# A change to a kernel

A Trainium2 kernel in Tile for eight cores. Each change is traced through the code before it is run; then its result is given, and at the end why.

## The inputs

From the reference program:

~~~python
kernel_name = 'mk_decoder_preln_d1_seqx_r4_80fc40'
~~~

The reference program's inputs, by name, type and shape, before any split over the cores:

~~~text
x: bfloat16 [8, 256, 512]
ctx_512: bfloat16 [8, 256, 128]
L0_attn_Wq: bfloat16 [512, 512]
L0_attn_Wkv: bfloat16 [512, 256]
L0_attn_Wo: bfloat16 [512, 512]
L0_attn_bo: bfloat16 [512]
L0_ffn_gate_w: bfloat16 [32, 512]
L0_ffn_gate_bias: bfloat16 [32]
L0_ffn_w1: bfloat16 [32, 512, 256]
L0_ffn_w2: bfloat16 [32, 256, 512]
L0_ffn_w3: bfloat16 [32, 512, 256]
L0_ffn_shared_gate: bfloat16 [512, 512]
L0_ffn_shared_up: bfloat16 [512, 512]
L0_ffn_shared_down: bfloat16 [512, 512]
~~~

## The kernel

This version passes the check below. Parts that the changes do not touch are left out, as marked.

~~~python
from contextlib import ExitStack
import ml_dtypes
import numpy as np
import concourse.bass as bass
from concourse import mybir
from concourse.libnrt import ArmIdentity
from concourse.replica_groups import crosses_d2d, dma_engine_bitmask_d2d
F32 = mybir.dt.float32
F16 = mybir.dt.float16
BF = mybir.dt.bfloat16
I32 = mybir.dt.int32
AF = mybir.ActivationFunctionType
ALU = mybir.AluOpType
AX = mybir.AxisListType
ET = mybir.EngineType
ALL8 = [list(range(8))]
MESH = ("core_a", "core_b", "hbm")
EPS = 1e-5
WARM = 36
MAXREC = 5000.0
ALLGOOD = int(np.float32(128 * 100).view(np.int32))
UN = [(0, 0), (0, 1), (1, 0), (1, 1)]
PREV = {5: (0, 0), 6: (0, 1), 7: (0, 2), 10: (0, 3), 13: (1, 0), 15: (1, 1)}
LOGIT = {9: (0, 0), 11: (0, 1), 12: (0, 2), 14: (0, 3)}
def input_shard_spec():
    return {
        "x": (MESH, None, None),
        "ctx_512": (MESH, None, None),
        "L0_ffn_w1": (MESH, None, None),
        "L0_ffn_w2": (MESH, None, None),
        "L0_ffn_w3": (MESH, None, None),
    }
# ... lines 33 to 45 left out
def _masked_distance():
    p = np.arange(128)[:, None, None]
    q = p + 128 * np.arange(2)[None, :, None]
    k = (64 + (64 + np.arange(192)) % 192)[None, None, :]
    d = np.abs(q - k)
    return np.where(d <= 64, -1e9, -d).astype(np.float32).reshape(128, -1)
def _const16():
# ... lines 53 to 55 left out
    iota256 = np.tile(np.concatenate([2 * p, 2 * p + 1])[None, :], (128, 1))
    c = np.arange(16)[None, :]
    tok = 2 * p[:, None] + 256 * (c // 2) + c % 2 - 2047
    iota16 = np.tile(np.arange(16)[None, :], (128, 1))
    iota8 = np.tile(np.arange(8)[None, :] - 64, (128, 1))
# ... lines 61 to 71 left out
def kernel(tc, ins, outs):
# ... lines 73 to 77 left out
    cf_np = np.concatenate([np.eye(128), np.tile(1e-30 * np.arange(1, 33)[None, :], (128, 1)),
                            np.tile((2.0 ** -0.5) ** np.arange(1, 17)[None, :], (128, 1)),
                            np.tile(2048.0 - 128.0 * (np.arange(16) // 2) - 1024.0 * (np.arange(16) % 2), (128, 1))], 1).astype(np.float32)
# ... lines 81 to 86 left out
    dxa = nc.dram_tensor("x3_all", [8, 128, 2, 512], F16)
    dob = nc.dram_tensor("slots_all", [2049, 256], BF)
    with tc.sbuf_pool(name="sb", bufs=1) as sb, tc.sbuf_pool(name="wk", bufs=2) as wk, \
# ... lines 90 to 92 left out
        def S(shape, dt, name, pool=sb, **kw):
            return pool.tile(shape, dt, name=name, **kw)
        def P1(dt=F32, shape=None):
            ncnt[0] += 1
            return ps.tile(shape or [128, 512], dt, name=f"s1_{ncnt[0]}", tag="s1", bufs=4)
        def P2(dt=F32, shape=None):
            ncnt[0] += 1
            return ps2.tile(shape or [128, 2, 512], dt, name=f"s2_{ncnt[0]}", tag="s2", bufs=2)
        mm = nc.tensor.matmul
        V, A, G = nc.vector, nc.scalar, nc.gpsimd
# ... lines 103 to 149 left out
        def cc(i):
            return c16[:, offs[i][0]:offs[i][1]]
# ... lines 152 to 170 left out
        def rstd_of(var, n, name):
            ve = S([128, n], F32, name + "_ve")
            V.tensor_scalar(out=ve[:], in0=var, scalar1=EPS, scalar2=None, op0=ALU.add)
            r = S([128, n], F32, name + "_r")
            G.tensor_tensor(out=r[:], in0=ve[:], in1=neghalf[:, 0:n], op=ALU.pow)
            return r
        def warm(n, wide=True):
            w = P1()
            if not wide:
                for _ in range(n):
                    mm(w[:, 0:128], lhsT=one16[:], rhs=one16[:], start=True, stop=True)
                return
            for _ in range(n // 4):
                mm(w[:], lhsT=one16[:], rhs=one16[:].unsqueeze(1).to_broadcast([128, 4, 128]), start=True, stop=True)
            for _ in range(n % 4):
                mm(w[:, 0:128], lhsT=one16[:], rhs=one16[:], start=True, stop=True)
        LV = slice(64, 256)
# ... lines 188 to 223 left out
        def kproj(h):
            kp = P1(F32, [128, 2, 256])
            for g in range(2):
                for k in range(4):
                    mm(kp[:, g, 0:192], lhsT=wkr[:, k, 2 * h + g].rearrange("p r d -> p (r d)"), rhs=xT[:, k, LV], start=k == 0, stop=k == 3)
            return kp
        def kcopy(h, kp):
            V.tensor_copy(out=kT[:, 2 * h:2 * h + 2, 0:128], in_=kp[:, :, 64:192])
            V.tensor_copy(out=kT[:, 2 * h:2 * h + 2, 128:256], in_=kp[:, :, 0:128])
        def qproj(h):
            qp = P1()
            for g in range(2):
                for k in range(4):
                    mm(qp[:, g * 256:g * 256 + 192], lhsT=wq[:, k, (2 * h + g) * 128:(2 * h + g + 1) * 128], rhs=xT[:, k, LV],
                       start=k == 0, stop=k == 3)
            return qp
        def qscale(h, qp):
            V.tensor_tensor(out=qT[:, 2 * h:2 * h + 2, LV], in0=qp[:].rearrange("p (g n) -> p g n", g=2)[:, :, 0:192],
                            in1=bc2[:, :, LV].to_broadcast([128, 2, 192]), op=ALU.mult)
# ... lines 243 to 256 left out
        on = S([128, 2, 512], F16, "on", tag="t2b")
# ... lines 258 to 265 left out
        before = S([128, 8], BF, "before")
# ... lines 267 to 283 left out
        def sa_mask(gp, jp):
            pe = pts[gp, jp]
            V.tensor_tensor(out=pe[:], in0=pe[:], in1=ali[:, gp, jp], op=ALU.mult)
        tks = {}
        def ctx_keys(h):
            tk = tks[h] = P1(BF, [128, 4, 256])
            for gg in range(4):
                g = 4 * h + gg
                for kc in range(2):
                    nc.tensor.transpose(tk[:, gg, kc * 128:(kc + 1) * 128], ctxr[:, kc, g].rearrange("p r d -> p (r d)"), idb[:])
# ... lines 294 to 299 left out
        def av(a, gp):
            o = avo[a, gp] = P1(F32, [128, 8, 33])
            for gl in range(2):
                g = 2 * gp + gl
                if a == 0:
                    for c in range(2):
                        mm(o[0:64, gl * 4:gl * 4 + 4, :], lhsT=one16[:, 0:64],
                           rhs=va[:, c, g, :].unsqueeze(1).to_broadcast([128, 4, 33]), start=c == 0, stop=c == 1)
                for j in range(4):
                    pe = pts[gp, j // 2]
                    for s, pp in (((0, hi),), ((1, lo), (2, hi)))[a]:
                        mm(o[pp, gl * 4 + j, :], lhsT=pe[:, j % 2, gl, s, :], rhs=va[:, s + 1, g, :], start=True, stop=True)
        def av_out(a, gp):
            o = avo[a, gp]
            r = rec1[:, a, gp * 8:gp * 8 + 8]
            V.reciprocal(out=r, in_=o[:, :, 32])
            V.tensor_tensor(out=on[:, a, gp * 256:(gp + 1) * 256].rearrange("p (h d) -> p h d", d=32),
                            in0=o[:, :, 0:32], in1=r.unsqueeze(2).to_broadcast([128, 8, 32]), op=ALU.mult)
        wps, q2ps = {}, {}
        def proj_x(a, alloc=P1):
            wp = wps[a] = alloc()
            mm(wp[:], lhsT=idb[:], rhs=x_sb[:, a, :], start=True, stop=False)
            mm(wp[:], lhsT=one16[:], rhs=bo[:], start=False, stop=False)
        def proj_t(a):
            tp = P1(F16, [128, 4, 128])
            for k in range(4):
                nc.tensor.transpose(tp[:, k, :], on[:, a, k * 128:(k + 1) * 128], id16e[:])
            return lambda eng: eng(out=oT[:, a], in_=tp[:])
        def proj_w(a, ks=range(4)):
            for k in ks:
                mm(wps[a][:], lhsT=oT[:, a, k, :], rhs=wo[:, k, :], start=False, stop=k == 3)
# ... lines 331 to 360 left out
        def ln2_lo(a, h):
            cs = slice(256 * h, 256 * h + 256)
            hs = slice(16 * h, 16 * h + 16)
            V.tensor_tensor(out=hl[:, a, hs, 1, :], in0=qn[:, a, cs].rearrange("p (h d) -> p h d", d=16), in1=hl[:, a, hs, 0, :],
                            op=ALU.subtract)
        def q2(a, h, copy=V.tensor_copy):
            tq = P1(F16, [128, 4, 128])
            for i in range(4):
                g = 4 * h + i
                nc.tensor.transpose(tq[:, i, :], hl[:, a, 4 * g:4 * g + 4].rearrange("p h t d -> p (h t d)"), id16e[:])
            copy(out=q2T[:, a, 4 * h:4 * h + 4], in_=tq[:])
# ... lines 372 to 383 left out
        def gate_consts():
            tg = P1(BF, [128, 4, 32])
            for k in range(4):
                nc.tensor.transpose(tg[:, k, :], gw[:, k * 128:(k + 1) * 128], idb[0:32, 0:32])
            V.tensor_copy(out=gwT[:], in_=tg[:])
            V.tensor_scalar(out=gwF[:], in0=gwT[:], scalar1=0.5, scalar2=None, op0=ALU.mult)
            V.tensor_scalar(out=gbf[:], in0=gb16[:], scalar1=0.5, scalar2=None, op0=ALU.add)
        def gate_sums():
            tc_ = P1(F32, [128, 32])
            for k in range(4):
                mm(tc_[:], lhsT=one16[:], rhs=gwT[:, k, :], start=k == 0, stop=k == 3)
            V.tensor_scalar(out=csg[:], in0=tc_[:], scalar1=0.5, scalar2=None, op0=ALU.mult)
# ... lines 396 to 409 left out
        def avs(u):
            a, gp, jp = u // 8, (u % 8) // 2, u % 2
            if jp == 0:
                avps[a, gp] = P1(F32, [128, 2, 4, 17])
            t = avps[a, gp]
            for gl in range(2):
                for jj in range(2):
                    for kc in range(2):
                        mm(t[:, gl, 2 * jp + jj, :], lhsT=sps[u][:, jj, gl, kc, :], rhs=vc[:, kc, 2 * gp + gl, :],
                           start=kc == 0, stop=kc == 1)
        def fin(a, gp):
            t = avps[a, gp]
            r = rec2[:, a, 8 * gp:8 * gp + 8]
            V.reciprocal(out=r, in_=t[:, :, :, 16].rearrange("p g h -> p (g h)"))
            tmp = S([128, 8, 16], F32, "xtmp", wk)
            V.tensor_tensor(out=tmp[:], in0=t[:, :, :, 0:16].rearrange("p g h d -> p (g h) d"),
                            in1=r.unsqueeze(2).to_broadcast([128, 8, 16]), op=ALU.mult)
            sl = slice(gp * 128, gp * 128 + 128)
            V.tensor_tensor(out=x2[:, a, sl], in0=tmp[:].rearrange("p h d -> p (h d)"), in1=x1[:, a, sl], op=ALU.add)
            V.bn_stats(out=st3[:, a, gp, :], in_=x2[:, a, sl])
        def xtr(a, gp, copy=V.tensor_copy):
            tx = P1(F32, [128, 128])
            nc.tensor.transpose(tx[:], x2[:, a, gp * 128:gp * 128 + 128], idf)
            copy(out=x2T[:, a, gp], in_=tx[:])
        def logits(a, gp):
            if gp == 0:
                lgs[a] = P1(F32, [128, 32])
            mm(lgs[a][:], lhsT=x2T[:, a, gp, :], rhs=gwF[:, gp, :], start=gp == 0, stop=gp == 3)
        def stats3(a):
            V.bn_aggr(out=mv3[:, a, :], in_=st3[:, a])
            r3s[a] = rstd_of(mv3[:, a, 1:2], 1, f"ln3{a}")
        def nm3(a):
            nm = r3s["nm"] = S([128, 1], F32, "nm3")
            V.scalar_tensor_tensor(out=nm[:], in0=mv3[:, a, 0:1], scalar=-1.0, in1=r3s[a][:], op0=ALU.mult, op1=ALU.mult)
        def norm3(a, x3h=x3h):
            if a == 0:
                V.tensor_scalar(out=x3h[:, a, :], in0=x2[:, a, :], scalar1=mv3[:, a, 0:1], scalar2=r3s[a][:, 0:1],
                                op0=ALU.subtract, op1=ALU.mult)
            else:
                A.activation(out=x3h[:, a, :], in_=x2[:, a, :], func=AF.Identity, scale=r3s[a][:, 0:1], bias=r3s["nm"][:, 0:1])
        def htr(a):
            tp = P1(F16, [128, 4, 128])
            for k in range(4):
                nc.tensor.transpose(tp[:, k, :], x3h[:, a, k * 128:(k + 1) * 128], id16e[:])
            A.copy(out=hT[:, :, a * 128:(a + 1) * 128], in_=tp[:])
        gsc = {}
        def gate_a(a):
            u, t = S([128, 32], F32, f"gu{a}"), S([128, 32], F32, f"gth{a}")
            V.scalar_tensor_tensor(out=u[:], in0=csg[:], scalar=mv3[:, a, 0:1], in1=lgs[a][:], op0=ALU.mult, op1=ALU.subtract)
            A.activation(out=t[:], in_=u[:], func=AF.Tanh, scale=r3s[a][:, 0:1])
            e, rd = S([128, 32], F32, f"gex{a}"), S([128, 1], F32, f"grd{a}")
            V.tensor_scalar(out=rd[:], in0=r3s[a][:], scalar1=2.0, scalar2=None, op0=ALU.mult)
            A.activation(out=e[:], in_=u[:], func=AF.Exp, scale=rd[:, 0:1])
            gsc[a] = e, t
        def gate_w(a):
            e = gsc[a][0]
            yield V.tensor_scalar(out=e[:], in0=e[:], scalar1=1.0, scalar2=None, op0=ALU.add)
            yield V.reciprocal(out=scr[:, a, :], in_=e[:])
        gts = {}
        def run(*steps):
            steps = list(steps)
            while steps:
                for st in list(steps):
                    try:
                        next(st)
                    except StopIteration:
                        steps.remove(st)
        def gate_bc(a):
            scb, gs = S([128, 32], F32, f"gscb{a}"), gss[a]
            g8, gt = S([128, 4, 8], F32, f"g8{a}"), S([128, 8], F32, f"gt{a}")
            gts[a] = scb, gt
            yield V.scalar_tensor_tensor(out=scb[:], in0=gsc[a][1][:], scalar=-0.5, in1=gbf[:], op0=ALU.mult, op1=ALU.add)
            for i in range(4):
                yield V.max(out=g8[:, i, :], in_=scb[:, i * 8:i * 8 + 8])
            yield V.tensor_tensor(out=gs[:, 0:4], in0=g8[:, :, 0], in1=g8[:, :, 1], op=ALU.add)
            yield V.max(out=gt[:], in_=gs[:])
        def gate_d(a, mk=mk):
            (scb, gt), gs = gts[a], gss[a]
            sel, tv = S([128, 32], F32, f"gsel{a}"), S([128, 8], F32, f"gtv{a}")
            yield V.scalar_tensor_tensor(out=sel[:].rearrange("p (g e) -> p g e", e=8), in0=gs[:, 0:4].unsqueeze(2).to_broadcast([128, 4, 8]),
                                         scalar=gt[:, 1:2], in1=scb[:].rearrange("p (g e) -> p g e", e=8), op0=ALU.is_ge, op1=ALU.mult)
            yield V.tensor_tensor(out=sel[:], in0=sel[:], in1=cte, op=ALU.subtract)
            yield V.max(out=tv[:], in_=sel[:])
            yield V.tensor_scalar(out=mk[:, a, :], in0=sel[:], scalar1=tv[:, 3:4], scalar2=None, op0=ALU.is_ge)
# ... lines 494 to 623 left out
        av(1, 1)
        av_out(1, 0)
        ln2_stats(0)
        av_out(1, 1)
        proj_x(1)
        warm(8)
        ot1 = proj_t(1)
        ln2_q(0, 0)
        ln2_lo(0, 0)
        ln2_q(0, 1)
        ot1(A.copy)
        gate_sums()
        warm(14, False)
        q2(0, 0)
        warm(8, False)
        scores(0)
        scores(1)
        ln2_lo(0, 1)
        proj_w(1)
        q2(0, 1)
        scores(2)
        avs(0)
        ln2_stats(1)
        scores(3)
        ln2_q(1, 0)
        ln2_q(1, 1)
        avs(1)
        ln2_lo(1, 0)
        ln2_lo(1, 1)
        x2T = S([128, 2, 4, 128], F32, "x2T", tag="t4e2")
        gss = []
        for a in range(2):
            t = S([128, 8], F32, f"gs{a}")
            V.memset(t[:], -3e38)
            gss.append(t)
        for u in range(2, 16):
            if u + 2 < 16:
                scores(u + 2)
            a, gp = u // 8, (u % 8) // 2
            if u in PREV:
                xtr(*PREV[u], copy=A.copy if u == 15 else V.tensor_copy)
            if u == 4:
                q2(1, 0)
            if u == 8:
                q2(1, 1)
            if u in LOGIT:
                logits(*LOGIT[u])
            avs(u)
            if u < 14:
                warm(4 if u < 5 else 3)
            if u == 2:
                fin(0, 0)
            if u == 4:
                fin(0, 1)
            if u % 2 == 1 and u > 3:
                fin(a, gp)
            if u == 9:
                stats3(0)
            if u == 11:
                norm3(0)
        def shared_mm(dst, w, c, fs=range(4)):
            for f in fs:
                for k in range(4):
                    mm(dst[:, f, c * 128:(c + 1) * 128], lhsT=w[:, k, f * 128:(f + 1) * 128], rhs=hT[:, k, c * 128:(c + 1) * 128],
                       start=k == 0, stop=k == 3)
        def shared_sig(c):
            cs = slice(c * 128, (c + 1) * 128)
            A.activation(out=th[:, :, cs], in_=sg[:, :, cs], func=AF.Tanh, scale=0.5)
            A.copy(out=sgc[:, c], in_=sg[:, :, cs])
        def shared_su(c):
            A.activation(out=suc[:, c], in_=su[:, :, c * 128:(c + 1) * 128], func=AF.Copy, scale=0.5)
        def shared_p(c):
            V.scalar_tensor_tensor(out=th[:, :, c * 128:(c + 1) * 128], in0=th[:, :, c * 128:(c + 1) * 128], scalar=1.0, in1=sgc[:, c],
                                   op0=ALU.add, op1=ALU.mult)
        def shared_h(c):
            V.tensor_tensor(out=sT[:, :, c * 128:(c + 1) * 128], in0=th[:, :, c * 128:(c + 1) * 128], in1=suc[:, c], op=ALU.mult)
        xtr(1, 2, A.copy)
        logits(1, 0)
        logits(1, 1)
        xtr(1, 3, A.copy)
        logits(1, 2)
        stats3(1)
        gate_a(0)
        g0 = gate_bc(0)
        good = S([128, 100], F16, "good")
        V.tensor_scalar(out=good[:], in0=chk[:], scalar1=MAXREC, scalar2=None, op0=ALU.is_le)
        logits(1, 3)
        gate_a(1)
        nm3(1)
        for _ in range(5):
            next(g0)
        gps = P1(F32, [1, 100])
        mm(gps[:], lhsT=one16[:, 0:1], rhs=good[:], start=True, stop=True)
        warm(17, False)
        gjunk, gsum = S([1, 100], F32, "gjunk"), S([1, 1], F32, "gsum")
        A.activation(out=gjunk[:], in_=gps[:], func=AF.Copy, accum_out=gsum[:])
        norm3(1)
        def rest0():
            yield from g0
            yield from gate_d(0)
        run(gate_bc(1), rest0())
        run(gate_d(1))
        run(gate_w(0), gate_w(1))
        main.enter_context(tc.manual_schedule(engines={ET.Pool}))
        flag = nc.values_load(gsum[:].bitcast(I32), engines=(ET.Pool, ET.Activation, ET.PE, ET.DVE, ET.SP),
                              skip_runtime_bounds_check_because="only compared")
        with tc.If(flag != ALLGOOD, preferred_fallthrough_block=False):
            exact()
        am = S([128, 8, 2, 32], BF, "am")
        aw = S([128, 8, 2, 32], F16, "aw")
        routing = ExitStack()
        c2 = routing.enter_context(tc.collective(replica_groups=ALL8, shared_outs=[am[:], dxa[:], aw[:]], sems=3, stream="m"))
        c2.remote_dma_broadcast_einops(am[:], mk[:], remote_sem=c2.sems[0], repeat="R p a e -> S p R a e")
        c2.remote_dma_broadcast_einops(dxa[:], x3h[:], remote_sem=c2.sems[1], repeat="R p a f -> S R p a f")
        c2.wait_inc(c2.sems[0], 16, acquire=[am[:]])
        sg, su = P2(F32, [128, 4, 256]), P2(F32, [128, 4, 256])
        hT = S([128, 4, 256], F16, "hT", tag="t2a")
        th = S([128, 4, 256], BF, "th", tag="t4f")
        sT = S([128, 4, 256], BF, "sT", tag="t2d")
        wgt = S([128, 2, 32], F32, "wgt")
        ws = S([128, 2], F32, "ws")
        htr(0)
        htr(1)
        shared_mm(sg, wsg, 0, (0, 1, 2))
        sgc, suc = S([128, 2, 4, 128], BF, "sgc", tag="t4b"), S([128, 2, 4, 128], BF, "suc", tag="t4c")
        mo = S([128, 16, 4], BF, "mo")
        V.tensor_copy(out=mo[:], in_=am[:].rearrange("p r a e -> p (r a) e")[:, :, bass.ds(pidv * 4, 4)])
        V.tensor_tensor(out=wgt[:], in0=scr[:], in1=mk[:], op=ALU.mult)
        V.tensor_reduce(out=ws[:], in_=wgt[:], axis=AX.X, op=ALU.add)
        V.tensor_scalar(out=ws[:], in0=ws[:], scalar1=1e-20, scalar2=0.5, op0=ALU.add, op1=ALU.mult)
        V.reciprocal(out=ws[:], in_=ws[:])
        wg16 = S([128, 2, 32], F16, "wg16")
        V.tensor_tensor(out=wg16[:], in0=wgt[:], in1=ws[:].unsqueeze(2).to_broadcast([128, 2, 32]), op=ALU.mult)
        pe_ps = P1(F32, [128, 16, 4])
        mm(pe_ps[:], lhsT=tri, rhs=mo[:], start=True, stop=False)
        for c in range(15):
            mm(pe_ps[:, c + 1:16, :], lhsT=one16[:], rhs=mo[:, c:c + 1, :].to_broadcast([128, 15 - c, 4]),
               start=False, stop=c == 14)
        shared_mm(sg, wsg, 0, (3,))
        shared_sig(0)
        warm(2)
        halves = (slice(0, 256), slice(256, 512))
        parts = [(c, cols) for cols in halves for c in range(2)]
        accs = {}
        def acc_of(i):
            if i in accs:
                return False
            accs[i] = P1() if i < 2 else bank()
            return True
        dps = {}
        def down(c, fs=range(4)):
            if c not in dps:
                dps[c] = P1()
            for f in fs:
                mm(dps[c][:], lhsT=sT[:, f, c * 128:(c + 1) * 128], rhs=wsd[:, f, :], start=f == 0, stop=f == 3)
        def down_add(c):
            V.tensor_tensor(out=x2[:, c, :], in0=x2[:, c, :], in1=dps[c][:], op=ALU.add)
        shared_mm(su, wsu, 0)
        shared_su(0)
        shared_mm(sg, wsg, 1, (0, 1))
        posi = S([128, 16, 4], I32, "posi")
        V.scalar_tensor_tensor(out=posi[:], in0=mo[:], scalar=-1024.0, in1=pe_ps[:], op0=ALU.mult, op1=ALU.add)
        plo, phi = S([128, 16, 4], I32, "plo"), S([128, 16, 4], I32, "phi")
        V.tensor_scalar(out=phi[:], in0=posi[:], scalar1=4, scalar2=None, op0=ALU.arith_shift_right)
        V.tensor_scalar(out=plo[:], in0=posi[:], scalar1=15, scalar2=None, op0=ALU.bitwise_and)
        oa = S([128, 16, 4, 16], F16, "oa", tag="t2e")
        obt = S([128, 16, 4, 8], F16, "obt")
        obv = S([128, 2, 16, 32], F16, "obv")
        V.tensor_tensor(out=obt[:], in0=phi[:].unsqueeze(3).to_broadcast([128, 16, 4, 8]),
                        in1=iota8.unsqueeze(1).unsqueeze(1).to_broadcast([128, 16, 4, 8]), op=ALU.is_equal)
        ip = P1(F32, [128, 64])
        for q in range(2):
            cs = slice(8 * q, 8 * q + 8)
            G.tensor_tensor(out=obv[:, 0, cs], in0=obt[:, cs].rearrange("p c e j -> p c (e j)"),
                            in1=tokid[:, cs].unsqueeze(2).to_broadcast([128, 8, 32]), op=ALU.mult)
            V.tensor_tensor(out=oa[:, cs], in0=plo[:, cs].unsqueeze(3).to_broadcast([128, 8, 4, 16]),
                            in1=iota16.unsqueeze(1).unsqueeze(1).to_broadcast([128, 8, 4, 16]), op=ALU.is_equal)
        c2.remote_dma_broadcast_einops(aw[:], wg16[:], remote_sem=c2.sems[2], repeat="R p a e -> S p R a e")
        c2.wait_inc(c2.sems[1], 16, acquire=[dxa[:]])
        c2.wait_inc(c2.sems[2], 16, acquire=[aw[:]])
        routing.close()
        def slots(t):
            for c in range(16):
                mm(ip[0:64, 32 * t:32 * t + 32], lhsT=oa[:, c].rearrange("p e r -> p (e r)"), rhs=obv[:, t, c, :],
                   start=c == 0, stop=c == 15)
        def slots_im(t):
            im = S([64, 32], F16, f"im{t}")
            V.tensor_tensor(out=im[:], in0=ip[0:64, 32 * t:32 * t + 32], in1=bdiag[0:64, :], op=ALU.mult)
            return im
        def slots_mm(im):
            ip2 = P1(F32, [128, 4, 8])
            mm(ip2[:], lhsT=rsel[0:64, :], rhs=im[:], start=True, stop=True)
            return ip2
        def slots_sum(t, ip2):
            isel = S([128, 4, 8], F32, f"isel{t}")
            V.tensor_tensor(out=isel[:], in0=ip2[:], in1=dsel.unsqueeze(1).to_broadcast([128, 4, 8]), op=ALU.mult)
            V.tensor_reduce(out=isum[:, 4 * t:4 * t + 4], in_=isel[:], axis=AX.X, op=ALU.add)
        shared_p(0)
        isum = S([128, 8], F32, "isum")
        slots(0)
        slots_sum(0, slots_mm(slots_im(0)))
        shared_mm(sg, wsg, 1, (2, 3))
        shared_sig(1)
        shared_mm(su, wsu, 1)
        shared_su(1)
        gidx = S([128, 4], I32, "gidx")
        V.tensor_scalar(out=gidx[:], in0=isum[:, 0:4], scalar1=2047.0, scalar2=None, op0=ALU.add)
        xg = [S([128, 512], F16, f"xg{e}") for e in range(4)]
        for e in range(4):
            G.indirect_dma_start(out=xg[e][:], out_offset=None, in_=dxa[:].rearrange("r p a f -> (r p a) f"),
                                 in_offset=bass.IndirectOffsetOnAxis(ap=gidx[:, e:e + 1], axis=0))
        own = P1(F32, [128, 2, 32])
        mm(own[:], lhsT=tri, rhs=mk[:], start=True, stop=False)
        mm(own[:, 1, :], lhsT=one16[:], rhs=mk[:, 0, :], start=False, stop=False)
        for r in range(8):
            for a in range(2):
                mm(own[:], lhsT=before[:, r:r + 1].to_broadcast([128, 128]), rhs=am[:, r, a, :].unsqueeze(1).to_broadcast([128, 2, 32]),
                   start=False, stop=r == 7 and a == 1)
        own_v = own[:].rearrange("p a (r e) -> p a r e", e=4)[:, :, :, 0:2]
        key, kin = S([128, 2, 8, 2], F32, "key"), S([128, 2, 8, 2], F32, "kin")
        shared_h(0)
        shared_p(1)
        shared_h(1)
        down(0)
        down(1, (0, 1))
        V.scalar_tensor_tensor(out=kin[:], in0=own_v, scalar=128.0, in1=mk[:].rearrange("p a (r e) -> p a r e", e=4)[:, :, :, 0:2],
                               op0=ALU.is_lt, op1=ALU.mult)
        V.tensor_tensor(out=key[:], in0=rowk.rearrange("p (r e) -> p r e", e=2).unsqueeze(1).to_broadcast([128, 2, 8, 2]), in1=own_v,
                        op=ALU.subtract)
        wo_ = S([128, 16, 4], F16, "wo_")
        V.tensor_copy(out=wo_[:], in_=aw[:].rearrange("p r a e -> p (r a) e")[:, :, bass.ds(pidv * 4, 4)])
        V.tensor_tensor(out=obv[:, 1].rearrange("p c (e j) -> p c e j", j=8), in0=obt[:],
                        in1=wo_[:].unsqueeze(3).to_broadcast([128, 16, 4, 8]), op=ALU.mult)
        gall = S([128, 8, 4], F32, "gall")
        with tc.collective(replica_groups=ALL8, shared_outs=[gall[:]], sems=1, stream="i") as ci:
            ci.remote_dma_broadcast_einops(gall[:], isum[:, 0:4], remote_sem=ci.sems[0], repeat="R p e -> S p R e")
            ci.wait_inc(ci.sems[0], 16, acquire=[gall[:]])
        gloc = S([128, 8, 4], F32, "gloc")
        def ex_t(e):
            tp = P1(F16, [128, 4, 128])
            for k in range(4):
                nc.tensor.transpose(tp[:, k, :], xg[e][:, k * 128:(k + 1) * 128], id16)
            xgT = S([128, 4, 128], F16, f"xgT{e}")
            (A.copy if e % 2 else V.tensor_copy)(out=xgT[:], in_=tp[:])
            xgTs[e] = xgT
        xgTs = {}
        ex_t(0)
        down(1, (2, 3))
        wide.close()
        ps3 = wide.enter_context(tc.psum_pool(name="ps3", bufs=1))
        hy = [ps3.tile([128, 512], F32, name=f"s3_{i}") for i in range(4)]
        nhy = [0]
        def bank():
            nhy[0] += 1
            return hy[(nhy[0] - 1) % 4][:]
        dobv = [dob[1024 * e:1024 * e + 1024, :].rearrange("(r p) f -> r p f", p=128) for e in range(2)]
        oball = [S([128, 8, 256 if e < 2 else 512], BF, f"oball{e}") for e in range(4)]
        got = S([128, 2, 4, 256], BF, "got", tag="t4d")
        kt, grow = S([128, 2, 8], F32, "kt"), S([128, 8], I32, "grow")
        obm = [S([128, 512], BF, f"obm{e}") for e in range(4)]
        ohT = S([128, 4, 8, 256], F16, "ohT")
        tts, hps, hds, todo = {}, {}, {}, [(e, r) for e in range(4) for r in range(8)]
        def ex_u(e, i):
            hps[e, i] = bank()[:, 0:256].rearrange("p (f n) -> p f n", f=2)
            w = (w1, w3)[i]
            for f in range(2):
                for k in range(4):
                    mm(hps[e, i][:, f, :], lhsT=w[:, e, k, f * 128:(f + 1) * 128], rhs=xgTs[e][:, k, :], start=k == 0, stop=k == 3)
            if i == 0:
                tts[e] = S([128, 2, 128], F32, "tt", wk)
                A.activation(out=tts[e][:], in_=hps[e, 0], func=AF.Tanh, scale=0.5)
        def ex_g(e, i):
            hp = hps[e, i]
            if i == 0:
                V.scalar_tensor_tensor(out=tts[e][:], in0=tts[e][:], scalar=1.0, in1=hp, op0=ALU.add, op1=ALU.mult)
            else:
                hds[e] = S([128, 2, 128], BF, "hd", wk)
                V.scalar_tensor_tensor(out=hds[e][:], in0=tts[e][:], scalar=0.5, in1=hp, op0=ALU.mult, op1=ALU.mult)
        def ex_d(e):
            yp = bank()
            for f in range(2):
                mm(yp, lhsT=hds[e][:, f, :], rhs=w2[:, e, f, :], start=f == 0, stop=f == 1)
            for n, cols in enumerate(halves):
                A.activation(out=obm[e][:, cols], in_=yp[:, cols], func=AF.Copy, scale=isum[:, 4 + e:5 + e])
        def send(e, n):
            dst, pat = (dobv[e], "R p f -> S R p f") if e < 2 and n else (oball[e][:, :, halves[n]], "R p f -> S p R f")
            c3.remote_dma_broadcast_einops(dst, obm[e][:, halves[n]], remote_sem=c3.sems[2 * e + n], repeat=pat)
        def onehots(n):
            for _ in range(n):
                e, r = todo.pop(0)
                V.tensor_scalar(out=ohT[:, e, r, :], in0=iota256, scalar1=gloc[:, r, e:e + 1], scalar2=None, op0=ALU.is_equal)
        def arrive(e, n):
            c3.wait_inc(c3.sems[2 * e + n], 16, acquire=[dobv[e] if e < 2 and n else oball[e][:, :, halves[n]]])
        def comb(e, c, n):
            first = acc_of(2 * n + c)
            for r in range(8):
                mm(accs[2 * n + c][:, halves[n]], lhsT=ohT[:, e, r, c * 128:(c + 1) * 128], rhs=oball[e][:, r, halves[n]],
                   start=first and r == 0, stop=e == 3 and r == 7)
        fo = S([128, 2, 512], BF, "fo")
        fin_ = S([128, 8, 2, 512], BF, "fall", tag="big")
        def done(i):
            c, cols = parts[i]
            V.tensor_tensor(out=fo[:, c, cols], in0=accs[i][:, cols], in1=x2[:, c, cols], op=ALU.add)
        def take(c, k):
            V.tensor_tensor(out=x2[:, c, halves[1]], in0=x2[:, c, halves[1]], in1=got[:, c, k, :], op=ALU.add)
        with tc.collective(replica_groups=ALL8, shared_outs=[dob[0:2048, :]] + [t[:] for t in oball], sems=8, stream="o") as c3:
            ex_u(0, 0)
            ex_t(1)
            ex_u(0, 1)
            slots(1)
            ex_g(0, 0)
            ex_g(0, 1)
            im1 = slots_im(1)
            ex_u(1, 0)
            wsl = slots_mm(im1)
            slots_sum(1, wsl)
            ex_d(0)
            send(0, 0)
            send(0, 1)
            ex_t(2)
            ex_u(1, 1)
            ex_t(3)
            ex_g(1, 0)
            ex_g(1, 1)
            V.tensor_scalar(out=gloc[:], in0=gall[:], scalar1=toff[:, 0:1], scalar2=None, op0=ALU.add)
            ex_u(2, 0)
            ex_u(2, 1)
            ex_d(1)
            send(1, 0)
            send(1, 1)
            ex_u(3, 0)
            ex_g(2, 0)
            onehots(1)
            ex_g(2, 1)
            ex_u(3, 1)
            ex_d(2)
            send(2, 0)
            onehots(5)
            ex_g(3, 0)
            onehots(2)
            ex_g(3, 1)
            arrive(0, 0)
            comb(0, 0, 0)
            ex_d(3)
            comb(0, 1, 0)
            send(3, 0)
            send(2, 1)
            onehots(8)
            V.tensor_tensor(out=key[:], in0=key[:], in1=kin[:], op=ALU.mult)
            for a in range(2):
                V.max(out=kt[:, a, :], in_=key[:, a].rearrange("p r e -> p (r e)"))
            V.tensor_scalar(out=grow[:].rearrange("p (a k) -> p a k", a=2), in0=kt[:, :, 0:4], scalar1=-1.0, scalar2=2048.0,
                            op0=ALU.mult, op1=ALU.add)
            onehots(16)
            down_add(0)
            down_add(1)
            arrive(1, 0)
            comb(1, 0, 0)
            comb(1, 1, 0)
            arrive(0, 1)
            arrive(1, 1)
            for a in range(2):
                for k in range(4):
                    G.indirect_dma_start(out=got[:, a, k, :], out_offset=None, in_=dob[:],
                                         in_offset=bass.IndirectOffsetOnAxis(ap=grow[:, 4 * a + k:4 * a + k + 1], axis=0))
                if a == 0:
                    send(3, 1)
            for e, n in ((2, 0), (3, 0), (2, 1), (3, 1)):
                arrive(e, n)
        comb(2, 0, 0)
        comb(2, 1, 0)
        comb(3, 0, 0)
        done(0)
        comb(3, 1, 0)
        done(1)
        for c, k in ((0, 0), (0, 1), (0, 2), (1, 0), (0, 3), (1, 1)):
            take(c, k)
        comb(2, 0, 1)
        comb(3, 0, 1)
        done(2)
        take(1, 2)
        take(1, 3)
        comb(2, 1, 1)
        comb(3, 1, 1)
        done(3)
        with ExitStack() as last:
            c4 = last.enter_context(tc.collective(replica_groups=ALL8, shared_outs=[fin_[:]], sems=4, stream="f"))
            main.close()
            for arm in tc.SwitchCoreId([ET.Pool, ET.SP, ET.Activation], n=128):
                chip = [ArmIdentity(int(arm) - int(arm) % 8 + k, n=128) for k in range(8)]
                peers = [next(a.pa for a in chip if a.logical == arm.logical - arm.logical % 8 + r) for r in range(8)]
                masks = [dma_engine_bitmask_d2d() if crosses_d2d(peers[r].pnc, peers[0].pnc) else 0xFFFF for r in range(8)]
                me = arm.logical % 8
                if not me:
                    nc.sync.dma_start(out=out[0].rearrange("(c p) d -> p c d", p=128)[:, :, halves[0]], in_=fo[:, :, halves[0]])
                    c4.wait_entry_barrier(synchronizes=[fin_[:]])
                for i, (c, cols) in enumerate(parts):
                    if me:
                        c4.remote_dma(fin_[:, me, c, cols], fo[:, c, cols], remote_sem=c4.sems[i], pid=peers[0].pnc,
                                      routing_id=peers[0].rid, dma_engine_mask=masks[me])
                    else:
                        c4.wait_inc(c4.sems[i], sum(m.bit_count() for m in masks[1:]), acquire=[fin_[:, r, c, cols] for r in range(1, 8)])
                        rows = slice(c * 128, (c + 1) * 128)
                        nc.scalar.dma_start(out=out[1:5, rows, cols].rearrange("b p d -> p b d"), in_=fin_[:, 1:5, c, cols])
                        nc.sync.dma_start(out=out[5:8, rows, cols].rearrange("b p d -> p b d"), in_=fin_[:, 5:8, c, cols])
                        for c, cols in parts[i + 2:i + 3]:
                            nc.sync.dma_start(out=out[0, c * 128:(c + 1) * 128, cols], in_=fo[:, c, cols])
~~~

## The check

Each version is built for the chip and then run in the instruction-level simulator with its race detector on. The run must end, and the outputs must be finite and agree with the reference within bounds. A version can fail by a data race, a semaphore race, a deadlock, NaN or inf, wrong values, a read of memory that it has not written, or a refusal by the build. The simulator fills memory that was never written with NaN and refuses most reads of bytes that still belong to an earlier tile. Tile gives a tile its slot at its first write; tiles of one tag take their slots in the order in which the code first writes them, while other ready work may be reordered; a deadlock over slots is found when the kernel is built. The race detector takes semaphore waits and drains, with what follows from them, as order. Queue order serves between TensorE's matmuls and transposes, except in the row-tile case below; on another engine it does not order a compute instruction's write after an earlier compute instruction's read, whatever the distance. It also counts as data races, when nothing orders them, two engines on one PSUM bank and 32-partition quadrant, reads included; two matmuls from different row tiles of one tiling mode into one bank and quadrant; and two Pool instructions in which different Q7 cores both read or both write the same 16 partitions, the cores being counted from each operand's start partition. A wait on an engine's compute instruction covers its earlier compute instructions. Most reads of SBUF or PSUM bytes last written under another tensor's name are refused, padding included.

## Change 1, to the kernel above

~~~diff
--- before.py
+++ after.py
@@ -821,8 +821,9 @@
         shared_p(0)
         isum = S([128, 8], F32, "isum")
         slots(0)
-        slots_sum(0, slots_mm(slots_im(0)))
+        im0 = slots_im(0)
         shared_mm(sg, wsg, 1, (2, 3))
+        slots_sum(0, slots_mm(im0))
         shared_sig(1)
         shared_mm(su, wsu, 1)
         shared_su(1)
@@ -845,7 +846,7 @@
         shared_p(1)
         shared_h(1)
         down(0)
-        down(1, (0, 1))
+        down(1)
         V.scalar_tensor_tensor(out=kin[:], in0=own_v, scalar=128.0, in1=mk[:].rearrange("p a (r e) -> p a r e", e=4)[:, :, :, 0:2],
                                op0=ALU.is_lt, op1=ALU.mult)
         V.tensor_tensor(out=key[:], in0=rowk.rearrange("p (r e) -> p r e", e=2).unsqueeze(1).to_broadcast([128, 2, 8, 2]), in1=own_v,
@@ -868,7 +869,7 @@
             xgTs[e] = xgT
         xgTs = {}
         ex_t(0)
-        down(1, (2, 3))
+        slots(1)
         wide.close()
         ps3 = wide.enter_context(tc.psum_pool(name="ps3", bufs=1))
         hy = [ps3.tile([128, 512], F32, name=f"s3_{i}") for i in range(4)]
@@ -928,15 +929,14 @@
             V.tensor_tensor(out=x2[:, c, halves[1]], in0=x2[:, c, halves[1]], in1=got[:, c, k, :], op=ALU.add)
         with tc.collective(replica_groups=ALL8, shared_outs=[dob[0:2048, :]] + [t[:] for t in oball], sems=8, stream="o") as c3:
             ex_u(0, 0)
+            im1 = slots_im(1)
             ex_t(1)
+            wsl = slots_mm(im1)
             ex_u(0, 1)
-            slots(1)
+            slots_sum(1, wsl)
             ex_g(0, 0)
             ex_g(0, 1)
-            im1 = slots_im(1)
             ex_u(1, 0)
-            wsl = slots_mm(im1)
-            slots_sum(1, wsl)
             ex_d(0)
             send(0, 0)
             send(0, 1)
~~~

### Trace

1. Hunks in order.
 - Hunk 1: `slots_im(0)` is kept as `im0`, and `shared_mm(sg, wsg, 1, (2, 3))` moves ahead of `slots_sum(0, slots_mm(im0))`. Touches `ip` cols 0:32, tile `im0`, PSUM `sg`, one s1 tile (`ip2`), `isum[:, 0:4]`.
 - Hunk 2: `down(1, (0, 1))` becomes `down(1)`, all four f into `dps[1]`.
 - Hunk 3: `down(1, (2, 3))` is replaced by `slots(1)`, which writes `ip[0:64, 32:64]` before `wide.close()`.
 - Hunk 4: inside c3, `slots(1)` goes; `im1` comes before `ex_t(1)`, `slots_mm(im1)` after it, `slots_sum(1, wsl)` after `ex_u(0, 1)`.

2. Hunk 1, data. `slots(0)` runs c = 0..15 into `ip[0:64, 0:32]`, start at c=0, stop at c=15. `im0` reads that, then `rsel[0:64, :]` × `im0` gives `ip2`, and `isel` and the reduce give `isum[:, 0:4]`. The moved `shared_mm` writes `sg[:, 2:4, 128:256]` from `wsg` and `hT`. `sg` is 4 x 256 fp32 = 4 KiB, so f=2,3 sit in its second bank. Is an open group there cleared by a start? Each f group runs k = 0..3 to its end before the next, and column ranges differ, so start clears only bits of finished groups; the Trainium skill's PSUM page states that data stay. `shared_sig(0)`'s reads of the same banks precede, and Tile orders that pair. `shared_sig(1)` still follows all four f. Closed.

3. Is `isum` read too early? `gidx` reads `isum[:, 0:4]` after `shared_su(1)`, which still follows `slots_sum(0, ...)`. `gall`'s broadcast comes later again. Closed by the line order.

4. Pool order is manual. Could Pool wait on something that waits on Pool? Pool runs `obv` products, the `aw` broadcast, the two c2 waits, the gathers on `gidx`, then the i collective. `isum[:, 0:4]` needs `obv[:, 0]` (earlier on Pool), `oa`, PE and DVE only. The `sg` matmuls now in front need `hT` and `wsg`, not a later Pool item. No cycle.

5. Hunk 2. `sT` for c=1 is written by `shared_h(1)` over all f, one line before `down(0)`. `down(1)` reads `sT[:, 0..3, 128:256]`: start at f=0, stop at f=3, uninterrupted in its own bank. The same four products are summed; `down_add(1)` reads much later.

6. Hunk 3: are `slots(1)`'s operands written? `oa` came in the q loop. `obv[:, 1]` comes from the `V.tensor_tensor` with `wo_`, whose copy reads `aw` after the c2 wait; that line stands before `gall`, hence before `ex_t(0)`. The name `ip` is still a live s1 tile. Start at c=0 clears bits over the bank × quadrants 0,1; cols 0:32 are complete and `im0` has read them already, with Tile ordering the DVE read against the PE write. `ip` is from `ps`, which P1 still uses after `wide.close()`, so the pool swap does not touch it.

7. Slots of tag s1, bufs=4. First-write order before: `ip`, `ip2`(0), `own`, `dps0`, `dps1`, tp0, tp1, `ip2`(1), tp2, tp3, accs0, accs1. After: the same list, since `slots(1)` and `down(1)` open nothing new there and `slots_mm(im1)` still follows `ex_t(1)`. Can it stick? At `dps1` live are `ip`, `own`, `dps0`, `dps1`: four, `ip2`(0) freed by `isel`. tp0 needs `own` freed by `kin` and `key`, which for their data wait only on `own`, `mk`, `rowk`. tp1 follows tp0's V copy, or takes `ip`'s place once `im1` has read it. `ip2`(1) takes whichever of tp1's or `ip`'s slots is free. tp2, tp3 cycle through the two places; accs0, accs1 take them last, while `dps0`, `dps1` stay to `down_add`. Each release depends only on tiles that do not need the slot it frees. No deadlock.

8. Hunk 4. `im1` reads `ip[0:64, 32:64]` after `slots(1)`; `wsl` after `im1`; `isum[:, 4:8]` is written by `slots_sum(1, wsl)` before `ex_d(0)`, whose `scale=isum[:, 4 + e:5 + e]` reads it. Does that write race with the broadcast of `isum[:, 0:4]`? Columns 4:8 and 0:4 are disjoint bytes. `ex_g(0, 0)` still follows `ex_u(0, 0)`'s tanh, and `hps[0, 1]` is written before `ex_g(0, 1)`.

9. Cross-core: `slots(1)` on PE waits for `aw`, whose sends precede every core's own wait and need `wg16` and what stands before them on Pool. The `gall` send needs nothing from `slots(1)`, so no ring of cores closes. Semaphore counts are untouched.

10. Weighing: no fault met. The riskiest new access is `slots(1)` writing `ip` ahead of the pool swap, closed by the `obv[:, 1]` write standing above `gall` and by the unchanged s1 order. The forecast is a pass.

Verdict before the run: it passes the check (chance of passing: 92 in 100).

### Result

The version passed the check.

## Why change 1 passed

A near version read memory that it had not written, or went out of bounds:

~~~text
concourse.bass_interp.WorkerFailure: Worker process crashed during simulation: 1 (exit code 1), 2 (exit code 1), 3 (exit code 1), 4 (exit code 1), 5 (exit code 1), 6 (exit code 1), 7 (exit code 1), 8 (exit code 1)
Worker 1 raised RuntimeError: Attempt to read data for sbuf tensor obv_1617 (id: 198) accessed memory that's uninitialized
(The other workers' errors are in this exception's `raised`, and on stderr.)
~~~

From that version to this one:

~~~diff
--- before.py
+++ after.py
@@ -822,6 +822,7 @@
         isum = S([128, 8], F32, "isum")
         slots(0)
-        slots_sum(0, slots_mm(slots_im(0)))
+        im0 = slots_im(0)
         shared_mm(sg, wsg, 1, (2, 3))
+        slots_sum(0, slots_mm(im0))
         shared_sig(1)
         shared_mm(su, wsu, 1)
@@ -846,6 +847,5 @@
         shared_h(1)
         down(0)
-        slots(1)
-        down(1, (0,))
+        down(1)
         V.scalar_tensor_tensor(out=kin[:], in0=own_v, scalar=128.0, in1=mk[:].rearrange("p a (r e) -> p a r e", e=4)[:, :, :, 0:2],
                                op0=ALU.is_lt, op1=ALU.mult)
@@ -870,5 +870,5 @@
         xgTs = {}
         ex_t(0)
-        down(1, (1, 2, 3))
+        slots(1)
         wide.close()
         ps3 = wide.enter_context(tc.psum_pool(name="ps3", bufs=1))
~~~

The easiest place to break is the moved `slots(1)`. Its matmuls use `rhs=obv[:, t, c, :]`, so t=1 reads `obv[:, 1]`. That half is written only by the `V.tensor_tensor` with `out=obv[:, 1].rearrange("p c (e j) -> p c e j", j=8)`, fed by `wo_`, which copies `aw`. Here `slots(1)` stands after `ex_t(0)`, below that write in the code, so Tile sees a read after a write and makes PE wait.

The near version put `slots(1)` between `down(0)` and `down(1, (0,))`, above the `kin`, `key`, `wo_` and `obv[:, 1]` lines. With the write traced later, nothing could make the read wait for it. Its run says "Attempt to read data for sbuf tensor obv_1617" is "uninitialized", which fits `obv[:, 1]`; `obv[:, 0]` had been filled by the Pool products in the q loop. The rule comes from the code and the message: dependencies follow the order in which the code issues accesses, so a consumer must stand below its producer.

The rest keeps its producers: `im0` is read from finished columns `ip[0:64, 0:32]`, `shared_h(1)` precedes the full `down(1)`, and `slots_sum(1, wsl)` precedes the `ex_d(0)` that uses `isum[:, 4 + e:5 + e]`.

On a chip. No chip run of this version is shown, and a pass in the simulator leaves that open.

The trace in hindsight. Step 6 decided it, naming the `obv[:, 1]` write and its place above `ex_t(0)`. Step 7's s1 list, recounted, holds: `ip`, `ip2`, `own`, `dps0`, `dps1`, tp0, tp1, second `ip2`, tp2, tp3, accs0, accs1, the same before and after; the tiles before `ip` (`pe_ps`, then the one that `warm(2)` opens) do not alter that. Its words "only on `own`, `mk`, `rowk`" match the `kin` and `key` lines. Step 4 is wrong in one item: Pool does not run the two c2 waits, since `wait_inc` as called here only declares a coming count, holds no engine, and makes later accesses of `dxa` and `aw` wait for it; the absence of a cycle does not turn on that. Step 7's claim that nothing deadlocks is settled by the build and run, and step 4's and step 9's absence of a cycle likewise. No step leaned on left-out lines for a verdict, though step 6 took `ps` as untouched by `wide.close()` without the pool lines being printed; the run bears that out.

To carry over. When a matmul group is hoisted, find the line that writes each slice of its operands and check that the new place is still below it; a half already written, such as `obv[:, 0]`, says nothing about the other.
